# Semaphore ordering of the Scalar-engine evacuation of the layer accumulators in a raw three-layer interaction kernel

A Trainium2 kernel in raw Bass, reviewed for correctness before it was run.

## The reference

~~~python
import numpy as np
import jax
import jax.numpy as jnp
def _softmax(x, axis=-1):
    return jax.nn.softmax(x, axis=axis)
def _gelu(x):
    return jax.nn.gelu(x, approximate=True)
def _silu(x):
    return jax.nn.silu(x)
def _sigmoid(x):
    return jax.nn.sigmoid(x)
def _layernorm(x, axis=-1, eps=1e-05):
    m = jnp.mean(x, axis=axis, keepdims=True)
    v = jnp.var(x, axis=axis, keepdims=True)
    return (x - m) / jnp.sqrt(v + eps)
def _scatter_add(tgt, idx, src, axis=0):
    return tgt.at[idx].add(src)
def _segment_sum(src, seg, n):
    return jax.ops.segment_sum(src, seg, n)
kernel_name = 'mk_rec_standalone_d1_rec_r8_6376e6'
def setup_inputs(seed: int=0):
    np.random.seed(seed)
    _w = jnp.asarray
    def _rec_inputs():
        import jax
        import jax.numpy as jnp
        _rk = jax.random.key(seed)
        r_x = -0.00103678 + 1.00048 * jax.random.normal(jax.random.fold_in(_rk, 1), (512, 40, 16), jnp.float32)
        return r_x
    r_x = _rec_inputs()
    def _L0_rec_setup():
        import jax, jax.numpy as jnp
        import numpy as np
        B, M, D = (256, 40, 16)
        LAYERS = [128, 128, 128]
        key = jax.random.key(seed)
        ks = jax.random.split(key, 8)
        s = 0.05
        x = jax.random.normal(ks[0], (B, M, D), jnp.float32)
        w0 = jax.random.normal(ks[1], (128, M * M), jnp.float32) * s
        b0 = jax.random.normal(ks[2], (128,), jnp.float32) * s
        w1 = jax.random.normal(ks[3], (128, 64 * M), jnp.float32) * s
        b1 = jax.random.normal(ks[4], (128,), jnp.float32) * s
        w2 = jax.random.normal(ks[5], (128, 64 * M), jnp.float32) * s
        b2 = jax.random.normal(ks[6], (128,), jnp.float32) * s
        wl = jax.random.normal(ks[7], (1, 64 * 3), jnp.float32) * s
        return {'x': x, 'w0': w0, 'b0': b0, 'w1': w1, 'b1': b1, 'w2': w2, 'b2': b2, 'wl': wl}
    _L0_rec_all = _L0_rec_setup()
    _L0_rec_in = {k: v for k, v in _L0_rec_all.items() if k in ('w0', 'b0', 'w1', 'b1', 'w2', 'b2', 'wl')}
    del _L0_rec_all
    return {'r_x': r_x, 'L0_rec_w0': _L0_rec_in['w0'], 'L0_rec_b0': _L0_rec_in['b0'], 'L0_rec_w1': _L0_rec_in['w1'], 'L0_rec_b1': _L0_rec_in['b1'], 'L0_rec_w2': _L0_rec_in['w2'], 'L0_rec_b2': _L0_rec_in['b2'], 'L0_rec_wl': _L0_rec_in['wl']}
def reference(r_x, L0_rec_w0, L0_rec_b0, L0_rec_w1, L0_rec_b1, L0_rec_w2, L0_rec_b2, L0_rec_wl):
    import jax
    import jax.numpy as jnp
    def _L0_rec_ref(x, w0, b0, w1, b1, w2, b2, wl):
        import jax, jax.numpy as jnp
        import numpy as np
        B, M, D = (256, 40, 16)
        LAYERS = [128, 128, 128]
        _, m, _ = x.shape
        prev = x
        direct = []
        for w, b in ((w0, b0), (w1, b1), (w2, b2)):
            h = prev.shape[1]
            o = w.shape[0]
            wr = w.reshape(o, h, m)
            out = jnp.einsum('bhd,bmd,ohm->bod', prev, x, wr) + b[None, :, None]
            out = jax.nn.relu(out)
            half = o // 2
            prev = out[:, :half]
            direct.append(out[:, half:])
        feat = jnp.concatenate(direct, axis=1).sum(-1)
        return feat @ wl.T
    y = _L0_rec_ref(r_x, L0_rec_w0, L0_rec_b0, L0_rec_w1, L0_rec_b1, L0_rec_w2, L0_rec_b2, L0_rec_wl)
    return y
_drawn_inputs = setup_inputs
def setup_inputs(seed=0):
    import zlib
    import numpy as np
    out = dict(_drawn_inputs(seed))
    spreads = {}
    factors = {'L0_rec_b2': 8.0}
    for name, (base, spread) in spreads.items():
        noise = np.random.default_rng([zlib.crc32(name.encode()), seed]).standard_normal(out[name].shape)
        drawn = base * np.exp(spread * noise) if base else spread * noise
        out[name] = jnp.asarray(drawn.astype(out[name].dtype))
    for name, factor in factors.items():
        out[name] = (out[name] * factor).astype(out[name].dtype)
    return out
~~~

## The kernel before

This version failed with a data race:

~~~text
RaceCondition: Single-core race (core 0)
WRITE(acc0) without proper synchronization with prior op READ(acc0) which is Activation instruction #1, but this WRITE is only synchronized with Activation instructions through #0.
Prior Instruction I-509 : ACT Activation wait:S[z_used]>=4 out=[dt.float32@direct01_set:[[1024, 64], [1, 1024]]] in=[dt.float32@acc0_set+65536:[[1024, 64], [1, 1024]], dt.float32@bias_sb_set+192:[[3, 64], [1, 1]], 1, 0] func=ActivationFunctionType.Relu  update:S[direct0_out]++1
Current Instruction I-510 : ACT Activation out=[dt.float32@acc0_set+65536:[[1024, 64], [1, 1024]]] in=[dt.float32@acc0_set:[[1024, 64], [1, 1024]], dt.float32@bias_sb_set:[[3, 64], [1, 1]], 1, 0] func=ActivationFunctionType.Relu 
~~~

~~~python
import concourse.bass as bass
from concourse import mybir
from contextlib import ExitStack
B, M, D = 512, 40, 16
N = B * D
O = 128
H = O // 2
CHUNK = 1024
CHUNKS = N // CHUNK
BANK = 512
HALVES = CHUNK // BANK
CB = CHUNK // D
SHIFTS = M // 2 + 1
SPT = 3
T0 = SHIFTS // SPT
P0 = M * SPT
COPIES = 8
XROWS = M + SHIFTS - 1
T1 = M // 2
GT = 4
GROUPS = T1 // GT
ZT = 2
ZSLOTS = 4
I0 = (T0 + ZT - 1) // ZT
I1 = T1 // ZT
GI = GT // ZT
FIRST = I0 + I1
STEP = I0 + 2 * I1
MARK = 4
def cin_kernel(nc, x, x8, w0a, w0b, w1, w2, bias, wl, out):
    fp32 = mybir.dt.float32
    ALU = mybir.AluOpType
    RELU = mybir.ActivationFunctionType.Relu
    AX = mybir.AxisListType.X
    ctx = ExitStack()
    with ctx:
        def sb(name, shape):
            return ctx.enter_context(nc.sbuf_tensor(name, shape, fp32))
        def pb(name, shape):
            return ctx.enter_context(nc.psum_tensor(name, shape, fp32))
        def sem(name):
            return ctx.enter_context(nc.semaphore(name))
        w0a_sb = sb("w0a_sb", [P0, T0, O])
        w0b_sb = sb("w0b_sb", [P0, T0, O])
        w0_sb = sb("w0_sb", [P0, T0, O])
        w1_sb = sb("w1_sb", [128, T1, O])
        w2_sb = sb("w2_sb", [128, T1, H])
        bias_sb = sb("bias_sb", [128, 3])
        wl_sb = sb("wl_sb", [128, 2])
        own = sb("own", [P0, CHUNK])
        shifted = sb("shifted", [P0, T0, CHUNK])
        fields = sb("fields", [128, T1, CHUNK])
        z = sb("z", [128, ZSLOTS, ZT, CHUNK])
        direct01 = sb("direct01", [128, CHUNK])
        direct2 = sb("direct2", [128, BANK])
        feat01 = sb("feat01", [128, B])
        feat2 = sb("feat2", [H, B])
        y_sb = sb("y_sb", [1, B])
        acc0 = pb("acc0", [128, CHUNK])
        acc1 = pb("acc1", [128, CHUNK])
        acc2 = pb("acc2", [128, BANK])
        y_ps = pb("y_ps", [1, B])
        w0_here = sem("w0_here")
        w1_here = sem("w1_here")
        w2_here = sem("w2_here")
        small_here = sem("small_here")
        w0_summed = sem("w0_summed")
        own_here = sem("own_here")
        shifted_here = [sem(f"shifted_here{k}") for k in range(I0)]
        fields_here = [sem(f"fields_here{g}") for g in range(GROUPS)]
        z_made = sem("z_made")
        z_used = sem("z_used")
        acc2_read = sem("acc2_read")
        direct0_out = sem("direct0_out")
        direct1_out = sem("direct1_out")
        prev0_made = sem("prev0_made")
        prev1_made = sem("prev1_made")
        feat01_done = sem("feat01_done")
        feat2_done = sem("feat2_done")
        y_done = sem("y_done")
        y_copied = sem("y_copied")
        y_stored = sem("y_stored")
        def tiles0(k):
            return ZT * k, min(ZT * (k + 1), T0)
        block = ctx.enter_context(nc.Block())
        @block.sync
        def _(sp):
            def load_own(c):
                src = bass.AP(x.tensor, x.offset + c * CHUNK, [[N, M], [0, SPT], [1, CHUNK]])
                sp.dma_start(own[:, :], src).then_inc(own_here, 16)
            def load_shifted(c, k):
                a, b = tiles0(k)
                for t in range(a, b):
                    src = bass.AP(x.tensor, x.offset + SPT * t * N + c * CHUNK, [[N, M], [N, SPT], [1, CHUNK]])
                    sp.dma_start(shifted[:, t, :], src).then_inc(shifted_here[k], 16)
            def load_fields(c, g):
                for j in range(GT * g, GT * (g + 1)):
                    src = bass.AP(x8.tensor, x8.offset + 2 * j * COPIES * N + c * CHUNK,
                                  [[N, 2 * COPIES], [0, H // COPIES], [1, CHUNK]])
                    sp.dma_start(fields[:, j, :], src).then_inc(fields_here[g], 16)
            load_own(0)
            load_shifted(0, 0)
            sp.dma_start(w0a_sb[:], w0a).then_inc(w0_here, 16)
            sp.dma_start(w0b_sb[:], w0b).then_inc(w0_here, 16)
            for k in range(1, I0):
                load_shifted(0, k)
            sp.dma_start(bias_sb[:], bias).then_inc(small_here, 16)
            sp.dma_start(wl_sb[:], wl).then_inc(small_here, 16)
            load_fields(0, 0)
            sp.dma_start(w1_sb[:], w1).then_inc(w1_here, 16)
            for g in range(1, GROUPS):
                load_fields(0, g)
            sp.dma_start(w2_sb[:], w2).then_inc(w2_here, 16)
            sp.wait_ge(z_made, I0)
            load_own(1)
            for k in range(I0):
                load_shifted(1, k)
            def turn(c, shifted_too):
                base = FIRST + STEP * c
                if shifted_too:
                    sp.wait_ge(z_made, base + I0)
                    load_own(c + 2)
                    for k in range(I0):
                        load_shifted(c + 2, k)
                for g in range(GROUPS):
                    sp.wait_ge(z_made, base + I0 + GI * (g + 1))
                    load_fields(c + 1, g)
            with sp.Fori(0, CHUNKS - 2) as c:
                turn(c, True)
            turn(CHUNKS - 2, False)
            sp.wait_ge(y_copied, 1)
            sp.dma_start(out, y_sb[0:1, :]).then_inc(y_stored, 16)
            sp.wait_ge(y_stored, 16)
        @block.vector
        def _(dve):
            def slot_free(n, slot_wait):
                if slot_wait:
                    dve.wait_ge(z_used, n - ZSLOTS + 1)
            def products0(c, n, slot, slot_wait=True):
                for k in range(I0):
                    a, b = tiles0(k)
                    if k == 0:
                        dve.wait_ge(own_here, 16 * (c + 1))
                    dve.wait_ge(shifted_here[k], 16 * (b - a) * (c + 1))
                    slot_free(n + k, slot_wait)
                    nc.vector.tensor_tensor(
                        z[0:P0, (slot + k) % ZSLOTS, 0:b - a, :], shifted[:, a:b, :],
                        own[:, None, :].to_broadcast([P0, b - a, CHUNK]), ALU.mult).then_inc(z_made, 1)
            def products12(n, slot, prev, k):
                slot_free(n + k, True)
                nc.vector.tensor_tensor(
                    z[:, (slot + k) % ZSLOTS, :, :],
                    prev[:, None, :].to_broadcast([128, ZT, CHUNK]),
                    fields[:, ZT * k:ZT * (k + 1), :], ALU.mult).then_inc(z_made, 1)
            def layer1(c, n, slot, sum2):
                dve.wait_ge(prev0_made, c + 1)
                for k in range(I1):
                    if k == MARK and sum2:
                        feature2(c - 1)
                    if k % GI == 0:
                        dve.wait_ge(fields_here[k // GI], 16 * GT * (c + 1))
                    products12(n, slot, acc0, k)
            def layer2(c, n, slot):
                dve.wait_ge(prev1_made, c + 1)
                for k in range(I1):
                    products12(n, slot, acc1, k)
            def feature01(c):
                dve.wait_ge(direct0_out, c + 1)
                dve.wait_ge(direct1_out, c + 1)
                nc.vector.tensor_reduce(feat01[:, bass.ds(c * CB, CB)],
                                        direct01[:, :].rearrange("p (b d) -> p b d", d=D),
                                        AX, ALU.add).then_inc(feat01_done, 1)
            def feature2(c):
                dve.wait_ge(acc2_read, c + 1)
                for i in range(HALVES):
                    nc.vector.tensor_reduce(feat2[:, bass.ds(c * CB + i * (CB // 2), CB // 2)],
                                            direct2[H * i:H * (i + 1), :].rearrange("p (b d) -> p b d", d=D),
                                            AX, ALU.add).then_inc(feat2_done, 1)
            dve.wait_ge(w0_here, 32)
            nc.vector.tensor_tensor(w0_sb[:], w0a_sb[:], w0b_sb[:], ALU.add).then_inc(w0_summed, 1)
            products0(0, 0, 0, slot_wait=False)
            layer1(0, I0, I0 % ZSLOTS, False)
            s = FIRST % ZSLOTS
            with dve.Fori(0, CHUNKS - 1) as c:
                n = FIRST + STEP * c
                products0(c + 1, n, s)
                feature01(c)
                layer2(c, n + I0, s + I0)
                layer1(c + 1, n + I0 + I1, s + I0 + I1, True)
            c = CHUNKS - 1
            feature01(c)
            layer2(c, FIRST + STEP * c, s)
            feature2(c)
            dve.wait_ge(y_done, 1)
            nc.vector.tensor_copy(y_sb[0:1, :], y_ps[0:1, :]).then_inc(y_copied, 1)
        @block.scalar
        def _(act):
            def evacuate(used, layer, acc, direct_out, prev_made):
                act.wait_ge(z_used, used)
                nc.scalar.activation(direct01[H * layer:H * (layer + 1), :], acc[H:O, :], RELU,
                                     bias=bias_sb[H:O, layer:layer + 1]).then_inc(direct_out, 1)
                nc.scalar.activation(acc[H:O, :], acc[0:H, :], RELU, bias=bias_sb[0:H, layer:layer + 1])
                nc.scalar.activation(acc[0:H, :], acc[0:H, :], RELU,
                                     bias=bias_sb[0:H, layer:layer + 1]).then_inc(prev_made, 1)
            def evacuate2(c, used):
                act.wait_ge(z_used, used)
                act.wait_ge(feat2_done, HALVES * c)
                nc.scalar.activation(direct2[:, :], acc2[:, :], RELU, bias=bias_sb[:, 2:3]).then_inc(acc2_read, 1)
            act.wait_ge(small_here, 32)
            evacuate(I0, 0, acc0, direct0_out, prev0_made)
            evacuate(FIRST, 1, acc1, direct1_out, prev1_made)
            with act.Fori(0, CHUNKS - 1) as c:
                n = FIRST + STEP * c
                act.wait_ge(feat01_done, c + 1)
                evacuate(n + I0, 0, acc0, direct0_out, prev0_made)
                evacuate2(c, n + I0 + I1)
                evacuate(n + STEP, 1, acc1, direct1_out, prev1_made)
            evacuate2(CHUNKS - 1, FIRST + STEP * (CHUNKS - 1) + I1)
        @block.tensor
        def _(pe):
            def layer0(n, slot):
                for k in range(I0):
                    a, b = tiles0(k)
                    pe.wait_ge(z_made, n + k + 1)
                    for t in range(a, b):
                        for h in range(HALVES):
                            last = nc.tensor.matmul(acc0[:, BANK * h:BANK * (h + 1)], w0_sb[:, t, :],
                                                    z[0:P0, (slot + k) % ZSLOTS, t - a, BANK * h:BANK * (h + 1)],
                                                    start=t == 0, stop=t == T0 - 1)
                    last.then_inc(z_used, 1)
            def layer1(n, slot):
                for k in range(I1):
                    pe.wait_ge(z_made, n + k + 1)
                    for t in range(ZT * k, ZT * (k + 1)):
                        for h in range(HALVES):
                            last = nc.tensor.matmul(acc1[:, BANK * h:BANK * (h + 1)], w1_sb[:, t, :],
                                                    z[:, (slot + k) % ZSLOTS, t % ZT, BANK * h:BANK * (h + 1)],
                                                    start=t == 0, stop=t == T1 - 1)
                    last.then_inc(z_used, 1)
            def layer2(n, slot):
                for k in range(I1):
                    pe.wait_ge(z_made, n + k + 1)
                    for t in range(ZT * k, ZT * (k + 1)):
                        for h in range(HALVES):
                            last = nc.tensor.matmul(acc2[H * h:H * (h + 1), :], w2_sb[:, t, :],
                                                    z[:, (slot + k) % ZSLOTS, t % ZT, BANK * h:BANK * (h + 1)],
                                                    start=t == 0, stop=t == T1 - 1)
                    last.then_inc(z_used, 1)
            pe.wait_ge(w0_summed, 1)
            layer0(0, 0)
            pe.wait_ge(w1_here, 16)
            layer1(I0, I0 % ZSLOTS)
            pe.wait_ge(w2_here, 16)
            s = FIRST % ZSLOTS
            with pe.Fori(0, CHUNKS - 1) as c:
                n = FIRST + STEP * c
                layer0(n, s)
                pe.wait_ge(acc2_read, c)
                layer2(n + I0, s + I0)
                layer1(n + I0 + I1, s + I0 + I1)
            c = CHUNKS - 1
            pe.wait_ge(acc2_read, c)
            layer2(FIRST + STEP * c, s)
            pe.wait_ge(feat01_done, CHUNKS)
            pe.wait_ge(feat2_done, HALVES * CHUNKS)
            nc.tensor.matmul(y_ps[0:1, :], wl_sb[:, 0:1], feat01[:, :], start=True, stop=False)
            nc.tensor.matmul(y_ps[0:1, :], wl_sb[0:H, 1:2], feat2[:, :], start=False, stop=True).then_inc(y_done, 1)
def kernel(r_x, L0_rec_w0, L0_rec_b0, L0_rec_w1, L0_rec_b1, L0_rec_w2, L0_rec_b2, L0_rec_wl):
    import numpy as np
    import concourse.bacc as bacc
    from concourse.bass_utils import run_bass_kernel_spmd
    fp32 = mybir.dt.float32
    xt = np.ascontiguousarray(np.asarray(r_x).transpose(1, 0, 2)).reshape(M, N)
    w0 = np.asarray(L0_rec_w0).reshape(O, M, M)
    m, t, i = np.meshgrid(np.arange(M), np.arange(T0), np.arange(SPT), indexing="ij")
    shift = SPT * t + i
    other = (m + shift) % M
    a = w0[:, m, other].transpose(1, 3, 2, 0)
    b = w0[:, other, m].transpose(1, 3, 2, 0)
    single = ((shift == 0) | (shift == M // 2)).transpose(0, 2, 1)
    b = np.where(single[..., None], np.zeros_like(b), b)
    def rows12(w):
        return np.asarray(w).reshape(O, H, T1, 2).transpose(3, 1, 2, 0).reshape(128, T1, O)
    b0, b1, b2 = (np.asarray(v) for v in (L0_rec_b0, L0_rec_b1, L0_rec_b2))
    wl = np.asarray(L0_rec_wl)[0]
    arrays = {
        "x": np.concatenate([xt, xt], 0)[:XROWS],
        "x8": np.repeat(xt, COPIES, 0),
        "w0a": a.reshape(P0, T0, O),
        "w0b": b.reshape(P0, T0, O),
        "w1": rows12(L0_rec_w1),
        "w2": rows12(L0_rec_w2)[:, :, H:],
        "bias": np.stack([b0, b1, np.concatenate([b2[H:], b2[H:]])], 1),
        "wl": np.stack([wl[:2 * H], np.concatenate([wl[2 * H:], wl[2 * H:]])], 1),
    }
    arrays = {k: np.ascontiguousarray(v) for k, v in arrays.items()}
    nc = bacc.Bacc("TRN2", target_bir_lowering=False, num_devices=1)
    args = [nc.dram_tensor(k, v.shape, fp32, kind="ExternalInput").ap() for k, v in arrays.items()]
    out = nc.dram_tensor("y", (B, 1), fp32, kind="ExternalOutput").ap()
    cin_kernel(nc, *args, out.rearrange("b one -> one b"))
    return run_bass_kernel_spmd(nc, [arrays], core_ids=[0]).results[0]["y"]
~~~

## The change

The kernel computes three compressed-interaction layers in eight chunks of 1024 columns. The Vector engine forms products, the Tensor engine contracts them into PSUM, and the Scalar engine applies bias and Relu. Evacuation first moves the upper 64 rows of an accumulator to `direct01`, then writes two copies of the activated lower 64 rows back into the same accumulator for the next layer's products. The change orders those three activations by having the Scalar engine wait on its own completions, through `direct_out` and a new semaphore `copy_made`.

~~~diff
--- before.py
+++ after.py
@@ -74,8 +74,9 @@
         direct0_out = sem("direct0_out")
         direct1_out = sem("direct1_out")
         prev0_made = sem("prev0_made")
         prev1_made = sem("prev1_made")
+        copy_made = sem("copy_made")
         feat01_done = sem("feat01_done")
         feat2_done = sem("feat2_done")
         y_done = sem("y_done")
         y_copied = sem("y_copied")
@@ -194,28 +195,31 @@
             dve.wait_ge(y_done, 1)
             nc.vector.tensor_copy(y_sb[0:1, :], y_ps[0:1, :]).then_inc(y_copied, 1)
         @block.scalar
         def _(act):
-            def evacuate(used, layer, acc, direct_out, prev_made):
+            def evacuate(c, used, layer, acc, direct_out, prev_made):
                 act.wait_ge(z_used, used)
                 nc.scalar.activation(direct01[H * layer:H * (layer + 1), :], acc[H:O, :], RELU,
                                      bias=bias_sb[H:O, layer:layer + 1]).then_inc(direct_out, 1)
-                nc.scalar.activation(acc[H:O, :], acc[0:H, :], RELU, bias=bias_sb[0:H, layer:layer + 1])
+                act.wait_ge(direct_out, c + 1)
+                nc.scalar.activation(acc[H:O, :], acc[0:H, :], RELU,
+                                     bias=bias_sb[0:H, layer:layer + 1]).then_inc(copy_made, 1)
+                act.wait_ge(copy_made, 2 * c + layer + 1)
                 nc.scalar.activation(acc[0:H, :], acc[0:H, :], RELU,
                                      bias=bias_sb[0:H, layer:layer + 1]).then_inc(prev_made, 1)
             def evacuate2(c, used):
                 act.wait_ge(z_used, used)
                 act.wait_ge(feat2_done, HALVES * c)
                 nc.scalar.activation(direct2[:, :], acc2[:, :], RELU, bias=bias_sb[:, 2:3]).then_inc(acc2_read, 1)
             act.wait_ge(small_here, 32)
-            evacuate(I0, 0, acc0, direct0_out, prev0_made)
-            evacuate(FIRST, 1, acc1, direct1_out, prev1_made)
+            evacuate(0, I0, 0, acc0, direct0_out, prev0_made)
+            evacuate(0, FIRST, 1, acc1, direct1_out, prev1_made)
             with act.Fori(0, CHUNKS - 1) as c:
                 n = FIRST + STEP * c
                 act.wait_ge(feat01_done, c + 1)
-                evacuate(n + I0, 0, acc0, direct0_out, prev0_made)
+                evacuate(c + 1, n + I0, 0, acc0, direct0_out, prev0_made)
                 evacuate2(c, n + I0 + I1)
-                evacuate(n + STEP, 1, acc1, direct1_out, prev1_made)
+                evacuate(c + 1, n + STEP, 1, acc1, direct1_out, prev1_made)
             evacuate2(CHUNKS - 1, FIRST + STEP * (CHUNKS - 1) + I1)
         @block.tensor
         def _(pe):
             def layer0(n, slot):
~~~

## The check

The check is the build for the chip, then a run in the instruction-level simulator with its race detector on. The run must end, and the outputs must be finite and agree with the reference within bounds. The ways it can end:

A. it passes
B. a data race: two accesses to the same memory (SBUF, PSUM or DRAM) that nothing orders, a PSUM bank conflict among them
C. a semaphore race: a wait that different increments can meet, or an increment or clear that is not ordered with a wait and can change what the wait sees
D. deadlock or hang: instructions wait on each other for ever, whether the build finds the cycle, the simulator stops, or the run times out
E. NaN or inf turns up in an output or on the way
F. wrong values: finite, but they differ from the reference by more than the check allows
G. a read of memory that was never written or still holds another tile's data, or an access out of bounds
H. the build refuses the kernel: no space, an operand or instruction that the hardware rules do not allow, or a check of the builder such as low-precision accumulation
I. the chip stops the program with an error

## The review, before the run

**Evacuation, the changed code.** The first activation reads `acc[H:O]` and the second overwrites it. `act.wait_ge(direct_out, c + 1)` now sits between them. The second reads `acc[0:H]` and the third overwrites it in place, after `act.wait_ge(copy_made, 2 * c + layer + 1)`.

Counts for `copy_made`: the prologue needs 1 and 2. Trip c passes `c + 1`, so it needs 2c+3 and 2c+4, ending at 16 on trip 6. The semaphore rises once per call and the calls alternate layer 0, layer 1, so each wait names exactly the preceding increment. `direct0_out` and `direct1_out` each rise once per chunk, which matches `c + 1`. A wait on an earlier instruction of the same engine cannot block itself.

`prev_made` follows the third activation, so it also covers the first two.

**acc0 and acc1 reuse.** PE starts layer 0 of chunk c+1 after `z_made >= n + 1`. That product comes after every layer 1 product of chunk c, so Vector's reads of `acc0` are finished. `acc1` is rewritten after `z_made >= n+I0+I1+1`, behind all layer 2 products. The Scalar writes precede these through `prev*_made`.

**PSUM banks.** The accumulators take 2+2+1 banks and `y_ps` one.
- While Scalar evacuates `acc0`, PE may write `acc2` and Vector may read `acc1`.
- While Scalar evacuates `acc1`, PE writes `acc0` and Vector multiplies from SBUF.
- While Scalar reads `acc2`, PE writes `acc1` and Vector reads `acc0`.

No bank is shared at any time.

**acc2 and direct2.** PE waits `acc2_read >= c`; Scalar waits `feat2_done >= 2c`. Vector's `feature2(c)` at `MARK` waits `acc2_read >= c+1`, which needs only layer 2 of chunk c, already emitted. No cycle.

The two halves open accumulation groups in one bank, on partitions 0–63 and 64–127. The Trainium skill's PSUM page makes the clear act per bank and 32-partition quadrant, so neither start clears the other's bits.

**direct01.** Overwritten after `feat01_done >= c+1`; Vector's reduce waits on both direct semaphores.

**z slots.** `FIRST % 4 = 2` and `STEP = 24` is a multiple of 4, so the static slot is right on every trip. Reuse waits `z_used >= n-3`. Increments of `z_used` total 14 + 7·24 + 10 = 192, the last Scalar wait. The short tile of layer 0 (`b - a = 1`) is written and read at the same width.

**DMA buffers.** `own` and `shifted` reload after `base + I0`, `fields` after the layer 2 products of that group. Each DMA wait asks for the full total (16 per `own` load, 64 per `fields` group), and the next chunk is issued only after Vector has consumed the last. `wl_sb` reaches PE through Scalar's `small_here` wait, then `direct0_out`, then `feat01_done`. This is indirect but ordered.

**Indices and layout.** The last shifted row is 18+39+2 = 59 of 60; the last `x8` row is 304+15 = 319 of 320. Field row p holds x[2j + p//64], matching `rows12`. Shifts 0 and 20 take one weight and the other shifts take both, giving 1600 pairs. Biases and `wl` halves line up.

**Space and numerics.** SBUF use is about 186 KB per partition. Data is fp32 throughout with ordinary magnitudes, and the bias is inside the Relu.

**Least trust.** The loops have not been exercised: the earlier run stopped in the first evacuation. Within them, the two reduces of `feature2` write `feat2` at register offsets with no wait between them. Their columns, c·64 and c·64+32, 32 wide each, are disjoint. Only a checker that widened a dynamic address to the whole tensor would object. Static slices of `z` were already told apart in the earlier run.

Chances: A 0.86, B 0.06, C 0.01, D 0.02, E 0.005, F 0.025, G 0.005, H 0.01, I 0.005.

Forecast: A.

## The result

The version passed the check.

## Why

**The place that failed before.** In `evacuate`, the first activation reads `acc[H:O, :]` and the second writes it. The earlier run stopped there: the write was "only synchronized with Activation instructions through #0". So program order on the Scalar engine did not count as ordering.

The line `act.wait_ge(direct_out, c + 1)` now stands between the two. `direct0_out` and `direct1_out` each rise once per chunk, so for chunk c the value c + 1 can only come from the activation just issued. Passing the loop's `c` instead of `c + 1` would ask for a value the previous chunk had already reached, and the old race would be back (not run).

**The second pair.** The second activation reads `acc[0:H, :]`, and the third overwrites it in place. `act.wait_ge(copy_made, 2 * c + layer + 1)` orders them. One semaphore serves both layers:
- The prologue waits for 1 and 2.
- Loop trip c waits for 2c+3 and 2c+4.
- The last trip, c = 6, ends at 16, which is two increments for each of eight chunks.

Waiting for `c + 1` here would be met too early: at chunk 0, layer 1, the value 1 already comes from layer 0 (not run). The order also matters for values. If the in-place activation ran first, the copy would apply bias and Relu twice.

**What `prev_made` now carries.** Only the third activation increments it. Because the third waits for the second and the second for the first, the increment stands for all three. From there the chain runs through `dve.wait_ge(prev0_made, c + 1)`, then `z_made`, then PE's `pe.wait_ge(z_made, n + k + 1)`, before PE writes `acc0` again. `acc1` follows the same path through `prev1_made`.

**Product slots.** Product n reuses the slot of product n − 4 and waits for `z_used` at n − 3. `FIRST` is 14 and `STEP` is 24, so the slot at the start of each trip is always 2. The total of `z_used` is 14 + 7·24 + 10 = 192, the value in the last `evacuate2`. A `STEP` that was not a multiple of 4 would make the static slot disagree with n.

**The shared bank of `acc2`.** Two accumulation groups are open at once, on partitions 0–63 and 64–127. The Trainium skill's "PSUM — Partial Sum Buffer" limits a start's clear to the bank and the 32-partition quadrants written, so neither group disturbs the other. Side by side in columns of one bank on the same partitions, the second start would clear the first group's bits (not run).

**Staging buffers.** `direct01` is overwritten only after `act.wait_ge(feat01_done, c + 1)`, and `direct2` only after `act.wait_ge(feat2_done, HALVES * c)`. The reduces that raise these have themselves waited for the writers.

**What the evidence settles.** The two versions differ only in the two waits, the new semaphore and the chunk argument. Without them the first evacuation races; with them the whole check passes. The earlier report names only the first pair, so it does not show that the `copy_made` wait is needed by itself. A version with one wait was not run. The other orderings are read from the code, and the pass agrees with them without testing each one alone.

## On a chip

The simulator pass leaves open timing and the chip's own PSUM collision behaviour, which the Trainium skill's "PSUM — Partial Sum Buffer" describes as an error plus wrong data when two engines touch one bank and quadrant at once. From the code, no two engines are on one accumulator's bank together, so none is expected. No chip run is shown.

## The review in hindsight

The forecast was right. For the reported pair the deciding step was the count for `direct0_out` and `direct1_out`, which each "rise once per chunk, which matches `c + 1`"; the count for `copy_made` was worked out correctly too: 1 and 2 in the prologue, then 2c+3 and 2c+4, so that "each wait names exactly the preceding increment". The walk over which engine holds which accumulator closed the risk of a bank conflict.

Two sentences say less than they rest on. "`prev_made` follows the third activation, so it also covers the first two" is right, but it does not name its reason. The two new waits, which the review had just checked, are enough to make the sentence true.

"Static slices of `z` were already told apart in the earlier run" is an inference. The tool message reports a race on `acc0` alone, and nothing printed reports on the slices of the tensor `z`.

The place given least trust, the two `feature2` reduces at register offsets, raised no objection. Their column ranges, c·64 and c·64 + 32, each 32 wide, are disjoint, as the review worked out.

## What to carry to other kernels

In raw code, where two instructions on one engine touch the same bytes and at least one writes them, check for a semaphore wait between them; the race detector here refused the pair of activations that relied on program order, while the matmuls that accumulate into one PSUM region passed without a wait on each other. When such a wait is added, count the semaphore over the prologue and every trip, and check that the value asked for cannot be reached by an earlier increment. A semaphore shared by two calls per trip needs both calls in its formula. Then check that the last increment of the sequence stands for all its steps before another engine relies on it.
